# A change to a kernel

A Trainium2 kernel in raw Bass. Each change is traced through the code before it is run; then its result is given, and at the end why.

## The inputs

From the reference program:

~~~python
kernel_name = 'mk_gnn_resnorm_d4_gnn_r64_be6ec7'
~~~

The reference program's inputs, by name, type and shape:

~~~text
x: float32 [50000, 128]
src: int32 [12500]
dst: int32 [12500]
edge_attr_128: float32 [12500, 128]
edge_type_8: int32 [12500]
L0_gnn_W1: float32 [384, 128]
L0_gnn_b1: float32 [128]
L0_gnn_W2: float32 [128, 128]
L0_gnn_b2: float32 [128]
L0_gnn_U1: float32 [256, 128]
L0_gnn_ub1: float32 [128]
L0_gnn_U2: float32 [128, 128]
L0_gnn_ub2: float32 [128]
L0_gnn_gamma: float32 [128]
L0_gnn_beta: float32 [128]
L1_gnn_W: float32 [128, 256]
L1_gnn_b: float32 [128]
L2_gnn_W_rel: float32 [8, 128, 128]
L2_gnn_W_self_w: float32 [128, 128]
L2_gnn_W_self_b: float32 [128]
L3_gnn_W1: float32 [256, 128]
L3_gnn_b1: float32 [128]
L3_gnn_W2: float32 [128, 1]
L3_gnn_b2: float32 [1]
L3_gnn_Wl: float32 [128, 128]
L3_gnn_bl: float32 [128]
~~~

## The kernel

This version passes the check below. Parts that the changes do not touch are left out, as marked.

~~~python
import concourse.bass as bass
from concourse import mybir
from contextlib import ExitStack
F32, BF16, I32, U32 = mybir.dt.float32, mybir.dt.bfloat16, mybir.dt.int32, mybir.dt.uint32
ALU = mybir.AluOpType
ACT = mybir.ActivationFunctionType
N, E, D, R = 50000, 12500, 128, 8
P, T = 125, 4
B = P * T
G = E // B
AW = 132
SINK = B
# ... lines 13 to 15 left out
def nth(amount, g, par):
    return (g - par) * (amount // 2) + amount
# ... lines 18 to 24 left out
class Banks:
    def __init__(self, m, products, read):
        self.m, self.K, self.read = m, products, read
    def bank(self, k):
        return self.m.pm[k % 3]
    def free(self, eng, g, k):
        before = k - 3 if k > 2 else max(range(k, self.K, 3)) - self.K
        if not (isinstance(g, int) and self.K * g + before < 0):
            eng.wait_ge(self.read, self.K * g + before + 1)
# ... lines 34 to 148 left out
class Dedupe:
    def __init__(self, nc, m, sb, sem, lead, width):
        self.nc, self.m, self.lead, self.width = nc, m, lead, width
        self.krow = [sb(f"krow{i}", [P, B], I32) for i in range(2)]
        self.key = sb("key", [P, T])
        self.same = sb("same", [P, T, B], BF16)
# ... lines 155 to 158 left out
        if lead:
# ... lines 160 to 163 left out
            self.off_done, self.lidx_done = sem("off_done"), sem("lidx_done")
    def dve_same(self, dve, g, par, ids):
        nc, m = self.nc, self.m
        if self.lead:
            dve.wait_ge(self.lidx_done, g)
        dve.wait_ge(self.same_done, g)
        nc.vector.tensor_copy(self.key[:, :], ids).then_inc(self.key_done, 1)
        dve.wait_ge(self.key_done, g + 1)
        dve.wait_ge(self.sum_mm, g)
        for j in range(T):
            last = nc.vector.tensor_scalar(self.same[:, j, :], self.krow[par][:, :], self.key[:, j:j + 1], None,
                                           ALU.is_equal)
        last.then_inc(self.same_done, 1)
        if self.lead:
            dve.wait_ge(self.same_done, g + 1)
            dve.wait_ge(self.cnt_mm, g)
            for j in range(T):
                last = nc.vector.tensor_tensor(self.early[:, j, :], self.same[:, j, j * P:(j + 1) * P],
                                               m.before[:, :], ALU.mult)
            last.then_inc(self.early_done, 1)
    def pe_count(self, pe, g):
        nc, m = self.nc, self.m
        pe.wait_ge(self.early_done, g + 1)
        pe.wait_ge(self.lidx_done, g)
        for i in range(T):
            for j in range(i + 1):
                lhs = self.early[:, i, :] if i == j else self.same[:, j, i * P:(i + 1) * P]
                last = nc.tensor.matmul(m.pz[0:P, i:i + 1], lhs, m.onesb[0:P, 0:1], start=(j == 0), stop=(j == i))
        last.then_inc(self.cnt_mm, 1)
    def dve_lead(self, dve, g, par, stored, summed):
        nc, m = self.nc, self.m
        dve.wait_ge(self.lidx_done, g)
# ... lines 196 to 203 left out
        dve.wait_ge(stored, nth(16, g, par) - 16)
        if not (isinstance(g, int) and g < 2):
            dve.wait_ge(summed, 64 * (g - 1))
        nc.vector.tensor_copy(self.lidx[par][:, :], self.off[:, :]).then_inc(self.lidx_done, 1)
# ... lines 208 to 217 left out
    def pe_sum(self, pe, g, msg):
# ... lines 219 to 223 left out
        for i in range(T):
            for j in range(T):
                for n, x in enumerate(parts):
                    last = nc.tensor.matmul(m.pa[i // 2][0:P, (i % 2) * AW:(i % 2) * AW + w],
                                            self.same[:, j, i * P:(i + 1) * P], x[:, j, :],
# ... lines 229 to 244 left out
def edges_mlp(nc, m, a):
    with ExitStack() as ctx:
        sb, sem, pool_sem = allocate(nc, m, ctx, "p0")
        ids = [sb(f"ids{i}", [P, 2 * T], I32) for i in range(2)]
# ... lines 249 to 256 left out
        ids_in = [sem(f"ids_in{i}") for i in range(2)]
# ... lines 258 to 266 left out
        mm_done, mm_read = sem("mm_done"), sem("mm_read")
        exp_done, ln_done, low_done, prepared = sem("exp_done"), sem("ln_done"), sem("low_done"), sem("prepared")
        sp_began, pool_began = sem("sp_began"), sem("pool_began")
        dd = Dedupe(nc, m, sb, sem, lead=True, width=AW)
# ... lines 271 to 273 left out
        banks = Banks(m, K, mm_read)
# ... lines 275 to 280 left out
        def _(sp):
            def until(signal, value):
                sp.wait_ge(signal, value)
                settled(sp, sp_began)
            def load(g, par):
                until(src_in[par], nth(64, g, par) - 64)
                until(dst_in[par], nth(64, g, par) - 64)
                if not (isinstance(g, int) and g < 2):
                    until(dd.same_done, g - 1)
                    until(t_done, J * (g - 1))
                sp.dma_start(ids[par][:, 0:T], src_v[bass.ds(g, 1), :, :].rearrange("g p t -> (g p) t"),
                             allow_slow_non_contiguous=True).then_inc(ids_in[par], 16)
                sp.dma_start(ids[par][:, T:2 * T], dst_v[bass.ds(g, 1), :, :].rearrange("g p t -> (g p) t"),
                             allow_slow_non_contiguous=True).then_inc(ids_in[par], 16)
                sp.dma_start(dd.krow[par][:, :], a["src"][bass.ds(B * g, B)].partition_broadcast(P)
                             ).then_inc(ids_in[par], 16)
                sp.dma_start(ea[par][:, :, :], ea_v[bass.ds(g, 1), :, :, :].rearrange("g p t n -> (g p) t n")).then_inc(ea_in[par], 16)
# ... lines 298 to 304 stand in the diff
                             gx[par][:, :, :].rearrange("p t n -> p (t n)")).then_inc(x_stored[par], 16)
# ... lines 306 to 311 stand in the diff
                until(dd.lidx_done, g + 1)
                sp.dma_start(m.lead[0][bass.ds(g, 1), :, :].rearrange("g p n -> (g p) n"),
                             dd.lidx[par][:, :].bitcast(I32)).then_inc(lead_stored[par], 16)
            load(0, 0)
            load(1, 1)
            for g in range(G):
                sp.dma_start(zero_v[0][g], m.zero[0:P, :]).then_inc(cleared, 16)
            for t in m.table:
                sp.dma_start(t[N:N + SINK, :].rearrange("(p r) n -> p (r n)", p=P),
# ... lines 321 to 333 stand in the diff
                sp.wait_ge(lead_stored[par], 16 * n)
            sp.wait_ge(cleared_next, 16 * G)
        @block.gpsimd
        def _(pool):
            clear_spent(pool, m)
            def gather(g, par):
                pool.wait_ge(ids_in[par], nth(48, g, par))
                pool.wait_ge(x_stored[par], nth(16, g, par) - 16)
                if not (isinstance(g, int) and g < 2):
                    pool.wait_ge(t_done, J * (g - 1))
                settled(pool, pool_began)
                for s, got in ((0, src_in), (1, dst_in)):
                    for j in range(T):
                        k = T * s + j
                        pool.indirect_dma_start(out=gx[par][:, k, :], out_offset=None, in_=a["x"][:, :],
                                                in_offset=index(ids[par][:, k:k + 1].bitcast(U32))
                                                ).then_inc(got[par], 16)
            def scatter(g, par):
                pool.wait_ge(dd.lidx_done, g + 1)
                pool.wait_ge(dd.sum_copied, 2 * (g + 1))
                pool.wait_ge(summed, 64 * g)
                settled(pool, pool_began)
                for j in range(T):
                    pool.indirect_dma_start(out=m.table[0][:, :], out_offset=index(dd.lidx[par][:, j:j + 1]),
                                            in_=out[par][:, j, :], in_offset=None, compute_op=ALU.add
                                            ).then_inc(summed, 16)
# ... lines 360 to 382 stand in the diff
            def turn(g, par, k, tiles):
                pe.wait_ge(t_copied, J * g + k + 1)
                bank = m.pt[(par * J + k) % 2]
                for j in range(T):
                    last = nc.tensor.transpose(bank[:, j * P:(j + 1) * P], tiles(j), m.ident[0:P, 0:P])
                last.then_inc(t_done, 1)
# ... lines 389 to 394 left out
            def node_output(g, par, q):
                k = [k for k in NODE if NODE[k] == q][0]
                pe.wait_ge(mm_read, K * g + k + 1)
# ... lines 398 to 400 left out
            def step(g, par):
                pe.wait_ge(dx_in[par], nth(32, g, par))
                pe.wait_ge(src_in[par], nth(64, g, par))
                turn(g, par, 0, lambda j: gx[par][:, j, :])
                pe.wait_ge(dst_in[par], nth(64, g, par))
                turn(g, par, 1, lambda j: gx[par][:, T + j, :])
                pe.wait_ge(ea_in[par], nth(16, g, par))
                turn(g, par, 2, lambda j: ea[par][:, j, :])
                turn(g, par, 3, lambda j: dx[par][:, j, :])
# ... lines 410 to 415 left out
                turn(g, par, 4, lambda j: dx[par][:, T + j, :])
                node_hidden(g, 1)
                turn(g, par, 5, lambda j: dx[par][:, 2 * T + j, :])
                node_hidden(g, 2)
                turn(g, par, 6, lambda j: dx[par][:, 3 * T + j, :])
                if not (isinstance(g, int) and g == 0):
                    dd.pe_sum(pe, g - 1, msg[:, :, :])
                node_hidden(g, 3)
                pe.wait_ge(mm_read, K * g + 0 + 1)
# ... lines 425 to 433 left out
                dd.pe_count(pe, g)
# ... lines 435 to 437 left out
            dd.pe_sum(pe, G - 1, msg[:, :, :])
        @block.scalar
        def _(act):
# ... lines 441 to 450 left out
            def sums(g, par):
                if not (isinstance(g, int) and g < 2):
                    act.wait_ge(summed, 64 * (g - 1))
                dd.act_sum(act, g, out[par])
            def step(g, par):
# ... lines 456 to 458 left out
                act.wait_ge(h_stored[par], nth(64, g, par) - 64)
# ... lines 460 to 464 left out
                if not (isinstance(g, int) and g == 0):
# ... lines 466 to 471 left out
        def _(dve):
# ... lines 473 to 475 left out
            def finish(g, k, buf, bias):
                dve.wait_ge(ln_done, 5 * g + HID[k] + 1)
                dve_softplus(nc, dve, low_done, 5 * g + HID[k] + 1, banks.bank(k)[:, 0:B], buf, bias
                             ).then_inc(mm_read, 1)
            def step(g, par):
# ... lines 481 to 485 left out
                dve.wait_ge(dd.sum_mm, g)
                nc.vector.tensor_copy(msg[:, :, 0:D], banks.bank(4)[0:P, :].rearrange("p (t n) -> p t n", t=T)
                                      ).then_inc(mm_read, 1)
                dve.wait_ge(ids_in[par], nth(48, g, par))
                dd.dve_same(dve, g, par, ids[par][:, 0:T])
                finish(g, 5, dhid[par][3][:, :], m.b_ub1)
                for q in range(Q):
                    if q == 3:
                        dd.dve_lead(dve, g, par, lead_stored[par], summed)
                    dve.wait_ge(mm_done, K * g + 7 + q)
                    nc.vector.bn_stats(m.stats[:, bass.ds(Q * g + q, 1), :].rearrange("p a b -> p (a b)"),
                                       banks.bank(6 + q)[:, 0:B]).then_inc(mm_read, 1)
            each_step(dve, step)
def nodes_mlp(nc, m, a):
    with ExitStack() as ctx:
        sb, sem, pool_sem = allocate(nc, m, ctx, "p1")
        ids = [sb(f"ids{i}", [P, 2 * T], I32) for i in range(2)]
# ... lines 503 to 510 left out
        ids_in = [sem(f"ids_in{i}") for i in range(2)]
# ... lines 512 to 517 left out
        mm_done, mm_read = sem("mm_done"), sem("mm_read")
# ... lines 519 to 528 left out
        def _(sp):
            def until(signal, value):
                sp.wait_ge(signal, value)
                settled(sp, sp_began)
            def load(g, par):
                if not (isinstance(g, int) and g < 2):
                    until(ga_in[par], nth(128, g, par) - 128)
                    until(t_done, J * (g - 1))
                sp.dma_start(ids[par][:, 0:T], src_v[bass.ds(g, 1), :, :].rearrange("g p t -> (g p) t"),
                             allow_slow_non_contiguous=True).then_inc(ids_in[par], 16)
                sp.dma_start(ids[par][:, T:2 * T], dst_v[bass.ds(g, 1), :, :].rearrange("g p t -> (g p) t"),
                             allow_slow_non_contiguous=True).then_inc(ids_in[par], 16)
                sp.dma_start(xs[par][:, :, :].rearrange("p t n -> p (t n)"),
                             m.state[0][bass.ds(g, 1), :, :].rearrange("g p n -> (g p) n")).then_inc(xs_in[par], 16)
            def store(g, par):
                sp.dma_start(zero_v[bass.ds(g, 1), :, :].rearrange("g p n -> (g p) n"),
                             m.zero[0:P, :]).then_inc(cleared_next, 16)
                until(deg_done, g + 1)
                sp.dma_start(m.degree[bass.ds(g, 1), :, :].rearrange("g p n -> (g p) n"),
                             deg[par][:, :]).then_inc(deg_stored[par], 16)
                for e, k in ((0, 1), (1, 2)):
                    until(mm_read, K * g + k + 1)
                    sp.dma_start(m.slot_hidden[bass.ds(2 * g + e, 1), :, :].rearrange("g p n -> (g p) n"),
                                 h1[par][e][:, :]).then_inc(h_stored[par], 16)
# ... lines 553 to 568 left out
        def _(pool):
            clear_spent(pool, m)
            def step(g, par):
                pool.wait_ge(ids_in[par], nth(32, g, par))
# ... lines 573 to 576 left out
                for k in range(2 * T):
                    pool.indirect_dma_start(out=ga[par][:, k, :], out_offset=None, in_=m.table[0][:, :],
                                            in_offset=index(ids[par][:, k:k + 1].bitcast(U32))).then_inc(ga_in[par], 16)
            def squares(g):
                pool.wait_ge(mm_read, K * g + 5)
# ... lines 582 to 595 left out
        def _(pe):
            def turn(g, k, tiles):
                pe.wait_ge(t_copied, J * g + k + 1)
                for j in range(T):
                    last = nc.tensor.transpose(m.pt[k % 2][:, j * P:(j + 1) * P], tiles(j), m.ident[0:P, 0:P])
                last.then_inc(t_done, 1)
# ... lines 602 to 607 left out
            def output(g, k, hid):
                pe.wait_ge(mm_read, K * g + k - 3 + 1)
# ... lines 610 to 623 left out
            def step(g, par):
                pe.wait_ge(xs_in[par], nth(16, g, par))
                turn(g, 0, lambda j: xs[par][:, j, :])
                pe.wait_ge(ga_in[par], nth(128, g, par))
# ... lines 628 to 643 left out
        def _(act):
# ... lines 645 to 653 left out
            def step(g, par):
# ... lines 655 to 657 left out
                act.wait_ge(h_stored[par], nth(32, g, par) - 32)
# ... lines 659 to 664 left out
        def _(dve):
            def finish(g, k, buf):
                dve.wait_ge(ln_done, 3 * g + k + 1)
                dve_softplus(nc, dve, low_done, 3 * g + k + 1, banks.bank(k)[:, 0:B], buf, m.b_ub1).then_inc(mm_read, 1)
# ... lines 669 to 672 left out
            def step(g, par):
                dve.wait_ge(ga_in[par], nth(128, g, par))
                dve.wait_ge(deg_stored[par], nth(16, g, par) - 16)
# ... lines 676 to 678 left out
                if not (isinstance(g, int) and g == 0):
# ... lines 680 to 686 left out
                nc.vector.tensor_copy(base[:, :, :], u0).then_inc(mm_read, 1)
                dve.wait_ge(mm_done, K * g + 5)
                dve.wait_ge(mm_read, K * g + 4)
                nc.vector.tensor_tensor(diff[:, :, :], u1, base[:, :, :], ALU.subtract).then_inc(diff_done, 1)
                nc.vector.tensor_tensor(both[:, :, :], u1, base[:, :, :], ALU.add).then_inc(mm_read, 1)
# ... lines 692 to 753 left out
def layers(nc, m, a, phase, out):
    plan = dense_plan(phase)
    S = len(plan)
    with ExitStack() as ctx:
        sb, sem, pool_sem = allocate(nc, m, ctx, f"l{phase}")
        ends = [("end", e) for e in range(2)]
        nodes = [("node", s, l) for s in range(S) for l in (3, 2, 1, 0)]
        if S == 2:
            units = [ends[0]] + nodes[0:4] + [ends[1]] + nodes[4:8]
        elif S == 1:
            units = ends + nodes
        else:
            units = ends
        U = len(units)
        def turns_of(u):
            if u[0] == "node":
# ... lines 770 to 776 stand in the diff
        order += [("turn", t) for t in turns_of(units[0])]
        for n, u in enumerate(units):
            if n + 1 < U:
                order += [("turn", t) for t in turns_of(units[n + 1])]
            order += [("y", u)]
# ... lines 782 to 789 stand in the diff
                        order += late.pop(0)
        order += [("norm", units[-1])]
        for piece in late:
            order += piece
        jobs = [t for kind, *t in order if kind == "turn"]
        jobs = [t[0] for t in jobs]
        prods = [p[1] if p[0] == "y" else p for p in order if p[0] in ("y", "rel", "z")]
        J, K = max(len(jobs), 1), len(prods)
        normed = [p[1] for p in order if p[0] == "norm"]
        ids = [sb(f"ids{i}", [P, 2 * T], I32) for i in range(2)]
# ... lines 800 to 804 left out
        if phase in (2, 4):
# ... lines 806 to 823 left out
        st, mv = sb("st", [P, U, T, 6]), sb("mv", [P, U, T, 2])
        logv, rstd, bias = (sb(x, [P, U, T]) for x in ("logv", "rstd", "bias"))
        width = D if phase == 1 else AW
        ids_in = [sem(f"ids_in{i}") for i in range(2)]
# ... lines 828 to 831 left out
        nx_in = [sem(f"nx_in{i}") for i in range(2)] if S else None
        n_stored = [sem(f"n_stored{i}") for i in range(2)] if S else None
# ... lines 834 to 837 left out
        mm_done, mm_read = sem("mm_done"), sem("mm_read")
        st_done, mv_done, log_done, rstd_done, x_done = (sem(x) for x in ("st_done", "mv_done", "log_done",
                                                                          "rstd_done", "x_done"))
        pre_part, pre_done, y_part = (sem(x) for x in ("pre_part", "pre_done", "y_part"))
        msg_done, msg_part = sem("msg_done"), sem("msg_part")
# ... lines 843 to 845 left out
        dd = Dedupe(nc, m, sb, sem, lead=(phase == 2), width=width) if phase < 4 else None
        banks = Banks(m, K, mm_read)
# ... lines 848 to 851 left out
        IDS = {1: 48, 2: 64, 3: 48, 4: 32}[phase]
# ... lines 853 to 857 left out
        def x_of(u, par):
            if u[0] == "end":
# ... lines 860 to 863 left out
        def layer_of(u):
            return phase - 1 if u[0] == "end" else u[2]
        def message(par):
            return xo[par][:, T:2 * T, :] if phase == 1 else msg[:, :, :]
        def count(seq, item, g):
            return len(seq) * g + seq.index(item) + 1
        def read(item, g):
            return K * g + prods.index(item) + 1 if item in prods else J * g + jobs.index(item) + 3
        def bank_of(item):
            return banks.bank(prods.index(item))
        def nodes_wait(eng, g, par, u):
            p = slot_par(u[1], par)
            if S == 2:
                eng.wait_ge(nx_in[p], 32 * (g + 1))
            else:
                eng.wait_ge(nx_in[p], nth(32, g, par))
        block = ctx.enter_context(nc.Block())
        @block.sync
        def _(sp):
            def until(signal, value):
                sp.wait_ge(signal, value)
                settled(sp, sp_began)
            def whole(t, g):
                return t[bass.ds(g, 1), :, :].rearrange("g p n -> (g p) n")
            def flat(t):
# ... lines 889 to 896 stand in the diff
                sp.dma_start(ids[par][:, T:2 * T], dst_v[bass.ds(g, 1), :, :].rearrange("g p t -> (g p) t"),
                             allow_slow_non_contiguous=True).then_inc(ids_in[par], 16)
                if phase < 4:
                    keys = a["dst" if phase == 2 else "src"]
                    sp.dma_start(dd.krow[par][:, :], keys[bass.ds(B * g, B)].partition_broadcast(P)
                                 ).then_inc(ids_in[par], 16)
                if phase == 2:
                    sp.dma_start(kinds[par][:, :], kind_v[bass.ds(g, 1), :, :].rearrange("g p t -> (g p) t"),
                             allow_slow_non_contiguous=True).then_inc(ids_in[par], 16)
                sp.dma_start(flat(xs[par][:, :, :]), whole(m.state[phase - 1], g)).then_inc(xs_in[par], 16)
                if phase in (2, 4):
                    sp.dma_start(deg[par][:, :], whole(m.degree, g)).then_inc(xs_in[par], 16)
                if phase == 1:
                    for e in range(2):
                        sp.dma_start(hs[par][e][:, :], whole(m.slot_hidden, 2 * g + e)).then_inc(xs_in[par], 16)
            def load_rows(g, par):
                if phase == 2:
                    return
                if not (isinstance(g, int) and g < 2):
                    until(summed, (128 if phase == 4 else 64) * (g - 1))
                for e in range(2 if phase == 4 else 1):
                    sp.dma_start(rows[par][:, T * e:T * (e + 1)], whole(m.lead[e], g)).then_inc(rows_in[par], 16)
# ... lines 919 to 922 left out
            def store_nodes(g, s, par):
                if phase == 1:
                    at = (g - 2, 1) if s == 0 else (g - 1, 0)
                elif isinstance(g, int) and g < 3:
                    at = {2: ((G - 2, 1), (G - 1, 0), (G - 1, 1)), 3: tuple((G - 3 + i, 2) for i in range(3))}[phase][g]
                else:
                    at = (g - 3, phase)
                until(x_done, count(normed, ("node", s, 3), g))
                if phase > 1 or not (isinstance(g, int) and (g < 1 or (g < 2 and s == 0))):
                    p = slot_par(s, par)
                    sp.dma_start(whole(oq[at[1]], at[0]), flat(m.xb[4][1 - p][:, :, :])).then_inc(n_stored[p], 16)
# ... lines 934 to 954 stand in the diff
            load(0, 0)
            load(1, 1)
            load_rows(0, 0)
            load_rows(1, 1)
            for g in range(ahead if S else 0):
                for s in range(S):
                    load_nodes(g, s, g % 2)
            def one(g, par):
                nodes_next = ahead if S and g + ahead < G else None
# ... lines 964 to 966 left out
            with sp.Fori(4, G - 3, 2) as g:
                step(g, 0, ahead if S else None, True)
                step(g + 1, 1, ahead if S else None, True)
# ... lines 970 to 976 left out
            for p in range(2 if S else 0):
                sp.wait_ge(n_stored[p], 16 * sum(slot_par(s, g % 2) == p for g in range(G) for s in range(S)))
            if phase == 1:
                sp.wait_ge(cleared_next, 16 * G)
        @block.gpsimd
        def _(pool):
            clear_spent(pool, m)
# ... lines 984 to 990 stand in the diff
                                            in_offset=index(ids[par][:, k:k + 1].bitcast(U32))).then_inc(ga_in[par], 16)
            def scatter(g, par):
                pool.wait_ge(dd.sum_copied, 2 * (g + 1))
                if phase == 2:
                    pool.wait_ge(dd.lidx_done, g + 1)
                else:
                    pool.wait_ge(rows_in[par], nth(ROWS, g, par))
                pool.wait_ge(summed, 64 * g)
                settled(pool, pool_began)
                for j in range(T):
                    at = dd.lidx[par][:, j:j + 1] if phase == 2 else rows[par][:, j:j + 1].bitcast(U32)
# ... lines 1002 to 1008 stand in the diff
                for k in range(T * e, T * e + T):
                    pool.indirect_dma_start(out=out[:, :], out_offset=index(rows[par][:, k:k + 1].bitcast(U32)),
                                            in_=xo[par][:, k, :], in_offset=None, bounds_check=N - 1,
# ... lines 1012 to 1046 stand in the diff
                pool.wait_ge(summed, 128 * G)
            else:
                split(G - 1, 0)
                scatter(G - 1, 0)
                pool.wait_ge(summed, 64 * G)
        @block.tensor
        def _(pe):
            def turn(g, par, job):
                kind, u = job
                if kind == "msg":
                    pe.wait_ge(x_done, count(normed, ("end", u), g))
                    tiles = xo[par][:, T * u:T * (u + 1), :]
                elif kind == "sum":
                    pe.wait_ge(pre_done, g + 1)
                    tiles = ga[par][:, T * u[1]:T * (u[1] + 1), 0:D]
                elif kind == "emb":
                    pe.wait_ge(pre_done, g + 1)
                    tiles = emb[:, T * u[1]:T * (u[1] + 1), :]
                else:
                    if u[0] == "end":
                        pe.wait_ge(xs_in[par], nth(XS, g, par))
                    elif u[1] == 0:
                        pe.wait_ge(x_done, U * g)
                    else:
                        pe.wait_ge(x_done, count(normed, ("node", 0, u[2] - 1), g))
                    tiles = x_of(u, par)[0]
                pe.wait_ge(t_copied, J * g + jobs.index(job) + 1)
                bank = m.pt[(par * J + jobs.index(job)) % 2]
                for j in range(T):
                    last = nc.tensor.transpose(bank[:, j * P:(j + 1) * P], tiles[:, j, :], m.ident[0:P, 0:P])
                last.then_inc(t_done, 1)
# ... lines 1078 to 1080 left out
            def y(g, par, u):
                l = layer_of(u)
                if l == 0:
                    if u[0] == "end":
                        pe.wait_ge(xs_in[par], nth(XS, g, par))
# ... lines 1086 to 1090 left out
                else:
                    w = {1: m.l1w[:, 0, :], 2: m.l2w[:, :], 3: m.wl[:, :]}[l]
                    pairs = [(xT[t], m.l1w[:, 1, :] if t[0] == "sum" else w) for t in turns_of(u)]
                    pe.wait_ge(t_copied, read(turns_of(u)[-1], g))
# ... lines 1095 to 1100 left out
                                                start=False, stop=(i == len(pairs) - 1 and j == T - 1))
                last.then_inc(mm_done, 1)
            def step(g, par):
                for kind, *arg in order:
                    if kind == "turn":
# ... lines 1106 to 1112 stand in the diff
                    elif kind == "rel":
                        j, h = arg
                        pe.wait_ge(t_copied, read(("msg", 0), g))
                        bank = product(g, ("rel", j, h))
                        nc.tensor.matmul(bank[0:P, :], xT[("msg", 0)][:, j * P:(j + 1) * P],
                                         m.wrel[:, 4 * h:4 * h + 4, :].rearrange("p r n -> p (r n)"),
                                         start=True, stop=True).then_inc(mm_done, 1)
                    elif kind == "z":
                        pe.wait_ge(t_copied, read(("msg", 1), g))
# ... lines 1122 to 1126 left out
                    elif kind == "logit":
                        pe.wait_ge(mm_read, read(("z",), g))
# ... lines 1129 to 1134 left out
            if phase < 4:
                dd.pe_sum(pe, G - 1, message(0))
        @block.scalar
        def _(act):
            nc.scalar.preload_act_table_set(TABLES)
            act.sem_inc(t_copied, 2)
            def step(g, par):
                for kind, *arg in order:
                    if kind == "turn":
# ... lines 1144 to 1147 left out
                    elif kind == "stat":
                        n = units.index(arg[0])
                        act.wait_ge(mv_done, U * g + n + 1)
                        nc.scalar.activation(logv[:, n, :], mv[:, n, :, 1], ACT.Ln, bias=m.eps[0:P, :]).then_inc(log_done, 1)
                        act.wait_ge(log_done, U * g + n + 1)
                        nc.scalar.activation(rstd[:, n, :], logv[:, n, :], ACT.Exp, scale=-0.5).then_inc(rstd_done, 1)
                    elif kind == "norm":
                        u, n = arg[0], units.index(arg[0])
                        o = x_of(u, par)[1]
                        act.wait_ge(bias_done, U * g + n + 1)
# ... lines 1158 to 1160 left out
                        last.then_inc(x_done, 1)
                    elif kind == "logit":
                        act.wait_ge(gate_arg, g + 1)
                        nc.scalar.activation(gate[:, :], gate[:, :], ACT.Exp, scale=-1.0).then_inc(gate_exp, 1)
                    elif kind == "sum" and not (isinstance(g, int) and g == 0):
                        copy_sums(g - 1, 1 - par)
            def copy_sums(g, par):
                if not (isinstance(g, int) and g < 2):
                    act.wait_ge(summed, 64 * (g - 1))
                dd.act_sum(act, g, sums[par])
# ... lines 1171 to 1177 left out
        def _(dve):
            if phase in (2, 3):
                nc.vector.memset(msg[:, :, D:AW], 0.0).then_inc(msg_part, 1)
                dve.wait_ge(msg_part, 1)
            if phase == 2:
                nc.vector.memset(msg[:, :, D:D + 1], 1.0).then_inc(msg_part, 1)
                dve.wait_ge(msg_part, 2)
            def tile(t, u, j):
                return t[:, T * u[1] + j, :]
            def prepare(g, par):
# ... lines 1188 to 1196 left out
                dve.wait_ge(ga_in[par], nth(128, g, par))
                if phase in (2, 4):
                    dve.wait_ge(xs_in[par], nth(XS, g, par))
# ... lines 1200 to 1207 left out
                elif phase == 3:
# ... lines 1209 to 1211 left out
                elif phase == 4:
# ... lines 1213 to 1227 left out
            def y(g, par, u):
# ... lines 1229 to 1231 left out
                dve.wait_ge(mm_done, count(prods, u, g))
                if u[0] == "end":
                    dve.wait_ge(xs_in[par], nth(XS, g, par))
                    dve.wait_ge(x_stored[par], nth(16, g, par) - 16) if phase < 4 else None
                    if phase == 4 and not (isinstance(g, int) and g < 2):
                        dve.wait_ge(summed, 128 * (g - 1))
                    if phase == 1 and not (isinstance(g, int) and g < 2):
                        dve.wait_ge(dd.sum_mm, g - 1)
                else:
                    if u[2] == 0:
                        nodes_wait(dve, g, par, u)
                    if u[2] == 3:
                        if S == 2:
                            dve.wait_ge(n_stored[slot_par(u[1], par)], 16 * g)
                        else:
                            dve.wait_ge(n_stored[slot_par(u[1], par)], nth(16, g, par) - 16)
                    else:
                        if u[1] == 0:
                            dve.wait_ge(t_done, J * g)
                        else:
                            dve.wait_ge(t_done, count(jobs, ("x", ("node", 0, u[2] + 1)), g))
                if l < 2:
                    nc.vector.tensor_tensor(o, bank, x, ALU.add).then_inc(mm_read, 1)
                else:
                    if l == 2 and u[0] == "end":
                        for j in range(T):
                            last = nc.vector.scalar_tensor_tensor(bank[:, j, :], tile(ga[par], u, j)[:, 0:D],
                                                                  factor[:, 0, T * u[1] + j:T * u[1] + j + 1],
                                                                  bank[:, j, :], ALU.mult, ALU.add)
                        last.then_inc(y_part, 1)
                        dve.wait_ge(y_part, 2 * g + u[1] + 1)
                    nc.vector.scalar_tensor_tensor(o, bank, 0.0, x, ALU.max, ALU.add).then_inc(mm_read, 1)
            def step(g, par):
                for kind, *arg in order:
                    if kind == "same":
                        dve.wait_ge(ids_in[par], nth(IDS, g, par))
                        dd.dve_same(dve, g, par, ids[par][:, T:2 * T] if phase == 2 else ids[par][:, 0:T])
                        if phase == 2:
                            nc.vector.tensor_copy(kindf[:, :], kinds[par][:, :]).then_inc(msg_part, 1)
                            dve.wait_ge(msg_part, 5 * g + 3)
                            nc.vector.tensor_tensor(kmask[:, :, :], kindf[:, :].unsqueeze(2).to_broadcast([P, T, R]),
# ... lines 1273 to 1278 stand in the diff
                    elif kind == "stat":
                        u, n = arg[0], units.index(arg[0])
                        o = x_of(u, par)[1]
                        dve.wait_ge(mm_read, read(u, g))
# ... lines 1283 to 1285 left out
                        dve.wait_ge(st_done, U * g + n + 1)
# ... lines 1287 to 1290 left out
                    elif kind == "norm":
                        n = units.index(arg[0])
                        dve.wait_ge(rstd_done, U * g + n + 1)
                        nc.vector.scalar_tensor_tensor(bias[:, n, :], mv[:, n, :, 0], -1.0, rstd[:, n, :], ALU.mult,
                                                       ALU.mult).then_inc(bias_done, 1)
                    elif kind == "rel":
                        j, h = arg
                        item = ("rel", j, h)
                        bank = bank_of(item)[0:P, :].rearrange("p (r n) -> p r n", r=4)
                        dve.wait_ge(mm_done, count(prods, item, g))
                        if h == 0:
                            if j == 1:
                                dve.wait_ge(msg_done, g)
                            else:
                                dve.wait_ge(msg_part, 5 * g + (5 if j == 2 else 6 if j == 3 else 2))
                        nc.vector.tensor_tensor(prod[j % 2][:, 4 * h:4 * h + 4, :], bank,
                                                kmask[:, j, 4 * h:4 * h + 4].unsqueeze(2).to_broadcast([P, 4, D]),
                                                ALU.mult).then_inc(mm_read, 1)
                        if h == 1:
                            dve.wait_ge(mm_read, read(item, g))
                            if j == 0:
                                dve.wait_ge(dd.sum_mm, g)
                            ins = nc.vector.tensor_reduce(msg[:, j, 0:D], prod[j % 2][:, :, :].rearrange("p r n -> p n r"),
                                                          mybir.AxisListType.X, ALU.add)
                            ins.then_inc(msg_done if j == T - 1 else msg_part, 1)
                    elif kind == "z":
                        bank = bank_of(("z",))[:, 0:B]
                        dve.wait_ge(mm_done, count(prods, ("z",), g))
                        dve.wait_ge(logit_mm, g)
                        nc.vector.tensor_scalar(hid[:, :], bank, m.b_v1, 0.0, ALU.add, ALU.max).then_inc(mm_read, 1)
                    elif kind == "logit":
# ... lines 1322 to 1324 left out
                    elif kind == "weigh":
                        dve.wait_ge(gate_exp, g + 1)
                        dve.wait_ge(dd.sum_mm, g)
                        nc.vector.tensor_scalar(gate[:, :], gate[:, :], 1.0, None, ALU.add).then_inc(msg_part, 1)
                        dve.wait_ge(msg_part, 2 * g + 2)
                        nc.vector.reciprocal(gate[:, :], gate[:, :]).then_inc(msg_part, 1)
                        dve.wait_ge(msg_part, 2 * g + 3)
                        nc.vector.tensor_copy(msg[:, :, D], gate[:, :])
                        dve.wait_ge(x_done, count(normed, ("end", 1), g))
# ... lines 1334 to 1343 left out
def drain(nc, m, out):
    with ExitStack() as ctx:
# ... lines 1346 to 1351 left out
        st_done, mv_done, log_done, rstd_done, x_done = (sem(x) for x in ("st_done", "mv_done", "log_done",
                                                                          "rstd_done", "x_done"))
# ... lines 1354 to 1359 left out
        def _(sp):
            for n, (t, l) in enumerate(units):
                if l == 3:
                    sp.wait_ge(x_done, n + 1)
# ... lines 1364 to 1367 left out
        def _(pe):
            for n, (t, l) in enumerate(units):
                bank = m.pt[n % 2]
                if n:
                    pe.wait_ge(x_done, n)
# ... lines 1373 to 1394 left out
        def _(dve):
            for n, (t, l) in enumerate(units):
# ... lines 1397 to 1418 left out
                last.then_inc(x_done, 1)
                dve.wait_ge(x_done, n + 1)
# ... lines 1421 to 1430 left out
        m.before = sb("before", [P, P], BF16)
# ... lines 1432 to 1457 left out
        m.lead = [dram(f"lead{i}", (G, P, T), I32) for i in range(2)]
# ... lines 1459 to 1463 left out
        for phase in (1, 2, 3):
# ... lines 1465 to 1487 left out
~~~

## The check

Each version is built for the chip and then run in the instruction-level simulator with its race detector on. The run must end, and the outputs must be finite and agree with the reference within bounds. A version can fail by a data race, a semaphore race, a deadlock, NaN or inf, wrong values, a read of memory that it has not written, or a refusal by the build. The simulator fills memory that was never written with NaN and refuses most reads of bytes that still belong to an earlier tile.

## Change 1, to the kernel above

~~~diff
--- before.py
+++ after.py
@@ -298,7 +298,7 @@
                 for lo, hi in ((0, 112), (112, P)):
                     sp.dma_start(dx[par][lo:hi, :, :].rearrange("p r n -> p (r n)"),
                                  x_v[bass.ds(g, 1), lo:hi, :].rearrange("g p n -> (g p) n")).then_inc(dx_in[par], 16)
-            def store(g, par):
+            def store(g, par, more=True):
                 until(src_in[par], nth(64, g, par))
                 until(dst_in[par], nth(64, g, par))
                 sp.dma_start(m.state[0][bass.ds(g, 1), :, :].rearrange("g p n -> (g p) n"),
@@ -306,6 +306,8 @@
                 sp.dma_start(zero_v[1][bass.ds(g, 1), :, :].rearrange("g p n -> (g p) n"),
                              m.zero[0:P, :]).then_inc(cleared_next, 16)
                 for k, q in NODE.items():
+                    if q == 3 and more:
+                        load(g + 2, par)
                     until(mm_read, K * g + k + 1)
                     sp.dma_start(m.hidden[bass.ds(Q * g + q, 1), :, :].rearrange("g p n -> (g p) n"),
                                  dhid[par][q][:, :]).then_inc(h_stored[par], 16)
@@ -321,13 +323,10 @@
                              m.zero[0:P, 0:T * AW]).then_inc(cleared, 16)
             with sp.Fori(0, G - 3, 2) as g:
                 store(g, 0)
-                load(g + 2, 0)
                 store(g + 1, 1)
-                load(g + 3, 1)
             store(G - 3, 0)
-            load(G - 1, 0)
-            store(G - 2, 1)
-            store(G - 1, 0)
+            store(G - 2, 1, False)
+            store(G - 1, 0, False)
             for par, n in ((0, (G + 1) // 2), (1, G // 2)):
                 sp.wait_ge(x_stored[par], 16 * n)
                 sp.wait_ge(h_stored[par], 64 * n)
@@ -360,23 +359,20 @@
             def split(g):
                 pool.wait_ge(mm_read, K * g + 4 + 1)
                 dd.pool_split(pool, g, msg[:, :, :])
+            def turn(g, par, more=True):
+                split(g)
+                if more:
+                    gather(g + 2, par)
+                scatter(g, par)
             gather(0, 0)
             gather(1, 1)
             pool.wait_ge(cleared, 16 * (G + 4))
-            split(0)
-            scatter(0, 0)
-            gather(2, 0)
-            split(1)
-            scatter(1, 1)
-            with pool.Fori(3, G, 2) as g:
-                gather(g, 1)
-                split(g - 1)
-                scatter(g - 1, 0)
-                gather(g + 1, 0)
-                split(g)
-                scatter(g, 1)
-            split(G - 1)
-            scatter(G - 1, 0)
+            turn(0, 0)
+            with pool.Fori(1, G - 2, 2) as g:
+                turn(g, 1)
+                turn(g + 1, 0)
+            turn(G - 2, 1, False)
+            turn(G - 1, 0, False)
             pool.wait_ge(summed, 64 * G)
         @block.tensor
         def _(pe):
@@ -770,7 +766,7 @@
                 return [("x", u)] if u[2] else []
             return {1: [], 2: [("x", u), ("sum", u)], 3: [("x", u)], 4: [("emb", u)]}[phase]
         order, jobs = [], []
-        summing = 3 if S == 2 else 1
+        summing = 3 if S == 2 else 2
         late = {1: [], 2: [[("turn", ("msg", 0))]] + [[("rel", j, h)] for j in range(T) for h in range(2)],
                 3: [[("turn", ("msg", 0)), ("turn", ("msg", 1))], [("z",)], [("logit",)], [("weigh",)]],
                 4: []}[phase]
@@ -782,8 +778,8 @@
             if n:
                 order += [("norm", units[n - 1])]
             order += [("stat", u)]
-            if n == summing and phase < 4:
-                order += [("sum",), ("same",)]
+            if phase < 4:
+                order += {0: [("sum",)], 1: [("same",), ("count",)], 2: [("lead",)]}.get(n - summing, [])
             if n >= 2:
                 for _ in range(2 if phase == 2 else 1):
                     if late:
@@ -889,8 +885,10 @@
                 return t.rearrange("p t n -> p (t n)")
             def load(g, par):
                 if not (isinstance(g, int) and g < 2):
-                    until(x_done, U * (g - 1))
-                    if phase < 4:
+                    until(mm_read, read(("end", 1), g - 2))
+                    if phase == 2:
+                        until(dd.lidx_done, g - 1)
+                    elif phase < 4:
                         until(dd.same_done, g - 1)
                 sp.dma_start(ids[par][:, 0:T], src_v[bass.ds(g, 1), :, :].rearrange("g p t -> (g p) t"),
                              allow_slow_non_contiguous=True).then_inc(ids_in[par], 16)
@@ -934,21 +932,28 @@
                 else:
                     sp.sem_inc(n_stored[slot_par(s, par)], 16)
             def step(g, par, nodes_next, load_next):
-                for s in range(S):
-                    store_nodes(g, s, par)
+                def next_nodes(s):
                     if nodes_next is not None:
                         until(x_done, count(normed, ("node", s, 0), g))
                         load_nodes(g + nodes_next, s, par if nodes_next == 2 else 1 - par)
                 if phase == 1:
                     sp.dma_start(whole(zero_v, g), m.zero[0:P, :]).then_inc(cleared_next, 16)
-                until(x_done, U * (g + 1))
+                if S:
+                    store_nodes(g, 0, par)
+                if S == 2:
+                    next_nodes(0)
+                if load_next:
+                    load(g + 2, par)
+                until(x_done, count(normed, ("end", 1), g))
                 if phase < 4:
                     sp.dma_start(whole(m.state[phase], g), flat(xo[par][:, :, :])).then_inc(x_stored[par], 16)
                 if phase == 2:
                     until(dd.lidx_done, g + 1)
                     sp.dma_start(whole(m.lead[1], g), dd.lidx[par][:, :].bitcast(I32)).then_inc(lead_stored[par], 16)
-                if load_next:
-                    load(g + 2, par)
+                if S == 2:
+                    store_nodes(g, 1, par)
+                if S:
+                    next_nodes(S - 1)
                 if not (isinstance(g, int) and (g == 0 or g == G - 1)):
                     load_rows(g + 1, 1 - par)
             ahead = 2 if S == 1 else 1
@@ -984,7 +989,7 @@
             def gather(g, par, e):
                 pool.wait_ge(ids_in[par], nth(IDS, g, par))
                 if not (isinstance(g, int) and g < 2):
-                    pool.wait_ge(x_done, U * (g - 1))
+                    pool.wait_ge(mm_read, read(("end", 1), g - 2))
                 settled(pool, pool_began)
                 for k in range(T * e, T * e + T):
                     pool.indirect_dma_start(out=ga[par][:, k, :], out_offset=None, in_=m.table[phase - 1][:, :],
@@ -1002,7 +1007,7 @@
                     pool.indirect_dma_start(out=m.table[phase][:, :], out_offset=index(at), in_=sums[par][:, j, :],
                                             in_offset=None, compute_op=ALU.add).then_inc(summed, 16)
             def finals(g, par, e):
-                pool.wait_ge(x_done, U * (g + 1))
+                pool.wait_ge(x_done, count(normed, ("end", e), g))
                 pool.wait_ge(rows_in[par], nth(ROWS, g, par))
                 pool.wait_ge(summed, 128 * g + 64 * e)
                 settled(pool, pool_began)
@@ -1012,35 +1017,34 @@
                                             oob_is_err=False).then_inc(summed, 16)
             def split(g, par):
                 if phase == 1:
-                    pool.wait_ge(x_done, U * (g + 1))
+                    pool.wait_ge(x_done, count(normed, ("end", 1), g))
                     dd.pool_split(pool, g, xo[par][:, T:2 * T, :])
                 else:
                     pool.wait_ge(msg_done, g + 1)
                     dd.pool_split(pool, g, msg[:, :, :])
-            def turn(g, par):
-                more = not isinstance(g, int) or g + 1 < G
+            def turn(g, par, more=True):
                 if phase == 4:
                     for e in range(2):
                         finals(g - 1, 1 - par, e)
                         if more:
-                            gather(g + 1, 1 - par, e)
+                            gather(g + 2, par, e)
                     return
-                if phase > 1 and more:
-                    gather(g + 1, 1 - par, 0)
-                    gather(g + 1, 1 - par, 1)
                 split(g - 1, 1 - par)
                 scatter(g - 1, 1 - par)
+                if phase > 1 and more:
+                    gather(g + 2, par, 0)
+                    gather(g + 2, par, 1)
             if phase > 1:
-                for g in range(2):
-                    gather(g, g, 0)
-                    gather(g, g, 1)
+                for g in range(3):
+                    gather(g, g % 2, 0)
+                    gather(g, g % 2, 1)
             turn(1, 1)
             turn(2, 0)
             with pool.Fori(3, G - 2, 2) as g:
                 turn(g, 1)
                 turn(g + 1, 0)
-            turn(G - 2, 1)
-            turn(G - 1, 0)
+            turn(G - 2, 1, False)
+            turn(G - 1, 0, False)
             if phase == 4:
                 finals(G - 1, 0, 0)
                 finals(G - 1, 0, 1)
@@ -1106,7 +1110,7 @@
                         turn(g, par, arg[0])
                     elif kind == "y":
                         y(g, par, arg[0])
-                    elif kind == "same" and phase == 2:
+                    elif kind == "count" and phase == 2:
                         dd.pe_count(pe, g)
                     elif kind == "sum" and not (isinstance(g, int) and g == 0):
                         dd.pe_sum(pe, g - 1, message(1 - par))
@@ -1273,6 +1277,8 @@
                                                     m.relation[:, :].unsqueeze(1).to_broadcast([P, T, R]),
                                                     ALU.is_equal).then_inc(msg_part, 1)
                             dve.wait_ge(msg_part, 5 * g + 4)
+                    elif kind == "lead":
+                        if phase == 2:
                             dd.dve_lead(dve, g, par, lead_stored[par], summed)
                     elif kind == "y":
                         y(g, par, arg[0])
~~~

### Trace

1. The hunks, in order.
 - edges_mlp SP: `load(g + 2, par)` moves into `store`, ahead of the `q == 3` wait. It touches ids, krow, ea, dx and ids_in, ea_in, dx_in.
 - edges_mlp Pool: `turn` becomes split, gather(g+2), scatter. It touches gx, src_in, dst_in, summed.
 - layers `summing`: 3 if S == 2, else 2 (was 1).
 - layers `order`: "sum", "same"+"count" and "lead" go to three successive units.
 - layers SP `load`: waits on mm_read of ("end", 1), plus lidx_done in phase 2, instead of all x_done.
 - layers SP `step`: load, stores and node loads are reordered.
 - layers Pool: gather, finals and split take narrower waits; gather runs two steps ahead (`range(3)`, `gather(g + 2, par)`).
 - PE: `pe_count` on "count". DVE: `dve_lead` on "lead".

2. Trip counts of phase 0. E = 12500 and B = 500, so G = 25. SP `Fori(0, G - 3, 2)` has g = 0..20 and stores 0..21, loading 2..23. `store(22, 0)` loads 24, and stores 23 and 24 pass False. Pool: `turn(0, 0)` gathers 2; `Fori(1, 23, 2)` turns 1..22 and gathers 3..24; turns 23 and 24 gather nothing. Each chunk is loaded and gathered once.

3. Does the earlier load overwrite live bytes in phase 0? load(2, 0) inside store(0) waits src_in[0] and dst_in[0] at nth(64, 2, 0) - 64 = 64, same_done at 1 and t_done at J. The gathers that use ids as offsets are over at 64 each; the seven transposes of ea and dx are over at J; `dve_same` has read ids and krow at same_done 1. `dve_lead(dve, g, par, stored, summed)` gets no ids argument, though lines 196 to 203 are left out, so a krow read there cannot be excluded from print. In the printed readers, `until(dd.same_done, g - 1)` and the t_done wait close it.

4. Can phase 0 block? gather(g+2) in turn(g) needs load(g+2), which needs same_done g+1 and t_done J*(g+1). `dve_same(g)` needs sum_mm g, from `pe_sum(g-1)`, and lidx_done g. The split of g-1 precedes in Pool's queue, in turn(g-1). `dve_lead(g-1)` waits summed 64*(g-2), that is scatters 0..g-3, also earlier. scatter(g-1) needs sum_copied 2*g, which ScalarE reaches once PE has done `pe_sum(g-1)` in step g after turn 6, with gather(g) issued long before. No edge returns to gather(g+2). gx is guarded by the x_stored and t_done waits in gather.

5. Values of S in layers. `dense_plan` is left out, but `store_nodes` gives phase 1 a position per s (0 and 1), while phases 2 and 3 use a position depending on g alone; two slots there would store to one place. So S = 2 in phase 1 (U = 10), S = 1 in phases 2 and 3 (U = 6), and phase 4 has none.

6. Phase 1. Units are end0, four nodes, end1, four nodes. Sum falls at n = 3, same at n = 4. load(g+2) waits mm_read of ("end", 1) in chunk g and same_done g+1. PE's use of hs and DVE's use of xs for both ends precede that mm_read; `dve_same` precedes the same_done count. `split(g)` waits for x_done of ("end", 1), the unit whose xo half it reads. SP reaches load after x_done of ("node", 0, 3) and, for next nodes, ("node", 0, 0), neither of which needs the coming load. Nothing fails here in the printed lines.

7. Phase 2 order. `late` starts as `[[("turn", ("msg", 0))]] + [[("rel", j, h)] ...]`, nine pieces. The loop pops `range(2 if phase == 2 else 1)` pieces from `n >= 2`, after the sum/same line. With summing = 2:
 - n = 2: "sum", then turn msg0, then rel(0, 0).
 - n = 3: "same", "count", then rel(0, 1), rel(1, 0).
 - n = 4: "lead", then rel(1, 1), rel(2, 0).
 - n = 5: rel(2, 1), rel(3, 0); after the last norm, rel(3, 1).
 Before the change, "same" stood at n = 1, ahead of every rel.

8. Does rel(0, 0) need anything that "same" makes? Yes. DVE's "rel" branch reads `kmask[:, j, 4 * h:4 * h + 4]`, here kmask[:, 0, 0:4]. The printed writer of kmask is the `ALU.is_equal` instruction in the "same" branch. In step 0, DVE therefore reaches rel(0, 0) before it.

9. Could a wait hold rel(0, 0) back? It waits mm_done for the product, then `dve.wait_ge(msg_part, 5 * g + (... else 2))`. For j = 0 and g = 0 that is msg_part >= 2. The two memsets before the loop already give 2. The kindf copy would give 3 and the mask 4, but both are later in the same DVE stream. So the wait passes with kmask unwritten. DVE has one in-order stream, so "same" cannot run early. PE issues rel(0, 0) after t_copied of ("msg", 0), which comes from step 0's end0 norm; the product does arrive.

10. Might kmask be initialised in left-out lines 806 to 823? Those sit in the allocation block; the printed DVE prologue of phase 2 fills only msg[:, :, D:AW] and the one-column. No printed line seeds kmask. In steps g >= 1 the read takes the mask of chunk g-1 for tile 0, relations 0 to 3, so values would be wrong as well, even with a seed.

11. What does the read see? kmask is allocated for this phase, so its bytes are either never written (NaN) or left by an earlier phase's tensor, which the check refuses to read. The product goes to prod[0], is reduced into msg[:, 0, 0:D] and then summed into the table.

12. Remaining phase 2 places. gather(2, 0), before the first scatter, needs load(2), which waits lidx_done 1; `dve_lead(0)` and `pe_count(0)` need no scatter, so no cycle. kinds is read before the lead in DVE order, so lidx_done covers it. Phase 3 starts its late pieces at n = 2 with turns, then z at n = 3; it has no kmask. Phase 4's finals(g, e) waits for ("end", e), the xo half it sends.

13. Ranking. The certain fault is rel(0, 0) of phase 2, step 0: on every schedule it reads kmask before the "same" branch writes it. It is met before the stale-mask values of later steps. The forecast is a failure by a read of memory not written in this phase; NaN or plain wrong values are the alternatives if the simulator lets the bytes through.

Verdict before the run: it reads memory that it has not written, or goes out of bounds (chance of passing: 3 in 100).

### Result

The version read memory that it had not written, or went out of bounds.

~~~text
RuntimeError: Attempt to read data for sbuf tensor l2_kmask (id: 162) accessed memory that's potentially conflicting with
  - l1_xT0 (line 43, 
~~~

## Trying a fix

Steps 8 to 11 found it: l2_kmask in the message is phase 2's kmask, and l1_xT0 is phase 1's leftover tensor; the message is cut there. Phase 2's "same" must precede the pieces popped at n = 2, so summing must be 1 there.

~~~diff
--- before.py
+++ after.py
@@ -767,5 +767,5 @@
             return {1: [], 2: [("x", u), ("sum", u)], 3: [("x", u)], 4: [("emb", u)]}[phase]
         order, jobs = [], []
-        summing = 3 if S == 2 else 2
+        summing = 3 if S == 2 else 1 if phase == 2 else 2
         late = {1: [], 2: [[("turn", ("msg", 0))]] + [[("rel", j, h)] for j in range(T) for h in range(2)],
                 3: [[("turn", ("msg", 0)), ("turn", ("msg", 1))], [("z",)], [("logit",)], [("weigh",)]],
~~~

In phase 2 "sum" now falls at n = 1, "same" and "count" at n = 2 ahead of the popped pieces, and "lead" at n = 3, so the mask is written before rel(0, 0). The msg_part counts and the order of products are those of the passing kernel. Phase 3 keeps its new placement. The remaining risk is a race or deadlock in phases 2 to 4, which the first fault could have hidden; the printed waits show no cycle. Chance of passing: 77 in 100.

The patched version passed the check.

The pass confirms that with "same" ahead of the n = 2 pieces the mask is written in time; the patched version was not run on a chip. The patch cures the fault. It gives up the later "sum" in phase 2 and keeps "same", "count" and "lead" spread. The cause's "summing must be 1 there" is too strong: starting the `late` pops at n = 3 in phase 2 would also put "same" first.

## Why change 1 failed

The check decides it: a VectorE read of SBUF must find bytes written under its own name. Before the change "same" stood at n = 1, ahead of every rel. That order protected kmask, together with the wait for `5 * g + 4` that the "same" branch makes after the mask write; the rel branch's own wait, at `5 * g + 2` for tile 0, does not count that write.

A chip would be harmed too, by the code's order: leftover bytes would act as the mask in step 0, and in later steps tile 0, relations 0 to 3, would use the previous chunk's mask (not run).

The trace in hindsight. Steps 7 to 9 decided it: the pop order, the only printed writer of kmask, and the wait at 2 that the memsets already meet.

Step 3 is false in "the seven transposes of ea and dx": seven turns are printed, but turns 0 and 1 read gx, so ea and dx account for five (turn 2, and turns 3 to 6). Its close at J stands.

The result settles steps 10 and 11: no left-out line seeds kmask first, and the bytes belonged to l1_xT0. Step 5 infers S from store positions because `dense_plan` is left out, and step 3 notes unseen lines of `dve_lead`.

Step 10's stale mask in later steps is gone in the patched version, where "same" writes kmask at n = 2, before that unit's pieces are popped.

To carry over. When a change moves a block later in a generated instruction order, list every value the block writes, and check for each reader that it still comes afterwards and that a wait or an explicit drain ahead of it, its own or an earlier one on its engine, covers that write rather than earlier increments only.
